# Latent attention, mixture of experts, gated recurrence and quantised FFN layers

A Trainium2 kernel in raw Bass, and a series of changes to it. Each change is traced through the code, then its result is given.

The kernel keeps a residual `X` of 16 token tiles of 128 rows in SBUF and runs several layers over it, phase by phase, with `phase_end` placing an all-engine barrier and clearing the semaphores. In the first attention phase the tensor engine makes latents, keys and fused weights in PSUM, and ACT and DVE copy them out, many as high parts and low remainders, so that fp32-like products are built from three matmuls. Each head then follows a Python list `plan`, in which scores, transposed probabilities, values, query projections and query turns of different positions are interleaved, after a lead that prepares the first positions. PE fills `pS`, `pT`, `pO` and `pQ`; ACT does the exponentials and high parts, DVE the maxima and low parts, GpSimd the rotary step. Counting semaphores order everything, and `done` subtracts what the lead or the head before has already counted.

## The inputs

The reference program's inputs, by name, type and shape:

~~~text
L0_attn_hidden_states: float32 [1, 2048, 256]
L0_attn_w_qa: float32 [192, 256]
L0_attn_q_a_ln_w: float32 [192]
L0_attn_w_qb: float32 [3072, 192]
L0_attn_w_kva: float32 [128, 256]
L0_attn_kv_a_ln_w: float32 [64]
L0_attn_w_kvb: float32 [4096, 64]
L0_attn_w_o: float32 [256, 2048]
L0_ffn_gate_weight: float32 [8, 256]
L0_ffn_gate_w: float32 [8, 176, 256]
L0_ffn_up_w: float32 [8, 176, 256]
L0_ffn_down_w: float32 [8, 256, 176]
L0_ffn_sh_gate_w: float32 [352, 256]
L0_ffn_sh_up_w: float32 [352, 256]
L0_ffn_sh_down_w: float32 [256, 352]
L1_attn_W_in: float32 [256, 256]
L1_attn_b_in: float32 [256]
L1_attn_W_gate: float32 [256, 256]
L1_attn_b_gate: float32 [256]
L1_attn_forget_lambda: float32 [256]
L1_ffn_wq_gate: int32 [704, 256]
L1_ffn_s_gate: float32 [704]
L1_ffn_wq_up: int32 [704, 256]
L1_ffn_s_up: float32 [704]
L1_ffn_wq_down: int32 [256, 704]
L1_ffn_s_down: float32 [256]
~~~

## The kernel

This version passes the check below. Parts that the changes do not touch are left out, as marked.

~~~python
from contextlib import ExitStack
import numpy as np
import concourse.bass as bass
from concourse import mybir
F32 = mybir.dt.float32
F32R = mybir.dt.float32r
BF16 = mybir.dt.bfloat16
F16 = mybir.dt.float16
I32 = mybir.dt.int32
ALU = mybir.AluOpType
ACT = mybir.ActivationFunctionType
AX = mybir.AxisListType
P = 128
T = 2048
D = 256
KD = D // P
NT = T // P
BT = 512
NB = T // BT
TPB = BT // P
H, QL, KVL, DN, DR, DV = 16, 192, 64, 128, 64, 128
DQ = KVL + DR
LAT = QL + KVL + DR
SCALE = float(DN + DR) ** -0.5
LN_EPS, RMS_EPS = 1e-5, 1e-6
MASKED = -1e30
NE, FE, FS = 8, 176, 352
FR = NE * FE
FM = FR + FS
NFM = -(-FM // P)
FQ = 704
NFQ = -(-FQ // P)
ZERO_POINT = 128.0
LRU_C = 8.0
LOG1P_TERMS = 9
class Chain:
    def __init__(self, eng, sem):
        self.eng, self.sem, self.n = eng, sem, 0
    def inc(self, ins):
        self.n += 1
        ins.then_inc(self.sem, 1)
    def wait(self):
        self.eng.wait_ge(self.sem, self.n)
def f(ap):
    return ap.bitcast(F32)
def build(nc, x, w_lat, w_qn, w_qpe, w_kn, w_v, w_o, q_ln, kv_ln, cos2, sin2, gw, wg, wu, wd, sel,
          l_in, l_gate, l_b, l_lam, qg, qu, qd, sg, su, sd, out):
    with ExitStack() as whole:
        sems = {}
        def sem(name):
            if name not in sems:
                sems[name] = whole.enter_context(nc.semaphore(name))
            return sems[name]
        used = {}
        def own(name):
            used[name] = used.get(name, 0) + 1
            return f"{name}_{used[name]}"
        def sb(ctx, name, shape, dt=F32):
            return ctx.enter_context(nc.sbuf_tensor(own(name), shape, dt))
        def ps(ctx, name, shape, dt=F32):
            return ctx.enter_context(nc.psum_tensor(own(name), shape, dt))
        def phase_end():
            nums = sorted(s.num for s in sems.values())
            nc.all_engine_barrier(sems_to_clear=range(nums[0], nums[-1] + 1))
        for name in ("dma_x", "dma_w", "dma_w2", "dma_w3", "dma_out", "gp", "dv", "ac", "a1", "a2", "a3", "a4", "p1", "p2", "p3", "p4", "p5",
                     "v1", "v2", "v3", "v4", "v5", "v6", "g1", "g2", "g3", "projected", "q_copied", "roped", "q_turned", "q_hi", "q_lo",
                     "scored", "maximum", "exped", "p_turned", "p_hi", "p_lo", "valued", "o_out"):
            sem(name)
        X = sb(whole, "X", [P, NT, D])
        ident = sb(whole, "ident", [P, P])
        identb = sb(whole, "identb", [P, P], BF16)
        maskb = sb(whole, "maskb", [P, P], BF16)
        mhalf = sb(whole, "mhalf", [P, NT * 2])
        stats = sb(whole, "stats", [P, NT, 6])
        mv = sb(whole, "mv", [P, NT, 2])
        rs = sb(whole, "rs", [P, NT])
        nmr = sb(whole, "nmr", [P, NT])
        def pool_rsqrt(pool, ch, dst, src, eps, scale=1.0):
            ch.inc(pool.tensor_scalar(dst, src, scale, eps, ALU.mult, ALU.add))
            ch.wait()
            return pool.tensor_tensor(dst, dst, mhalf[:, 0:dst.shape[1]], ALU.pow)
        def add_normed(dve, ch, t, y, tmp, varied="v2", read="v5"):
            ch.inc(dve.bn_stats(stats[:, t, :], y))
# ... lines 84 to 92 left out
        with ExitStack() as att:
# ... lines 94 to 105 left out
            with ExitStack() as pre:
# ... lines 107 to 128 left out
                with nc.Block() as block:
                    @block.sync
                    def _(sp):
                        for g in range(4):
                            sp.dma_start(X[:, 4 * g:4 * g + 4, :], x[:, 4 * g:4 * g + 4, :]).then_inc(sem("dma_x"), 16)
                        sp.dma_start(wl[:], w_lat).then_inc(sem("dma_w"), 16)
                        sp.dma_start(cs[:], cos2).then_inc(sem("dma_w2"), 16)
                        sp.dma_start(sn[:], sin2).then_inc(sem("dma_w2"), 16)
                    @block.scalar
                    def _(act):
# ... lines 139 to 146 left out
                        act.dma_start(wv[:], w_v).then_inc(w3, 16)
                        act.dma_start(wo[:], w_o).then_inc(w3, 16)
                        for t in range(NT):
                            b = t % 2
                            act.wait_ge(sem("p1"), t + 1)
                            if t >= 2:
                                act.wait_ge(sem("p2"), t - 1)
                            act.activation(xnT[:, b], pt[b][:, 0:D].rearrange("p (k n) -> p k n", k=KD), ACT.Copy).then_inc(sem("a1"), 1)
                            act.wait_ge(sem("p2"), t + 1)
                            if t:
                                act.wait_ge(sem("a2"), t)
                            act.activation(junk[:], pl[b][:, 0:QL], ACT.Square, accum_out=ss[:, t, 0:1]).then_inc(sem("ac"), 1)
                            act.wait_ge(sem("ac"), t + 1)
                            act.activation(junk[:, 0:KVL], pl[b][:, QL:QL + KVL], ACT.Square,
                                           accum_out=ss[:, t, 1:2]).then_inc(sem("a2"), 1)
                        for j in range(H // 2):
                            act.wait_ge(sem("p5"), j + 1)
                            act.activation(Wvo_hi[0:64, j], pa[j % 2][0:64, 0:D], ACT.Copy).then_inc(sem("a3"), 1)
                            act.activation(Wvo_hi[64:128, j], pa[j % 2][64:128, D:2 * D], ACT.Copy).then_inc(sem("a3"), 1)
                    @block.gpsimd
                    def _(pool):
# ... lines 168 to 190 left out
                        for t in range(NT):
                            if t + 1 < NT:
                                deviation(t + 1)
                            pool.wait_ge(sem("a2"), t + 1)
                            ch.inc(pool.tensor_scalar(rr[:, t, 0:1], ss[:, t, 0:1], 1.0 / QL, RMS_EPS, ALU.mult, ALU.add))
                            ch.inc(pool.tensor_scalar(rr[:, t, 1:2], ss[:, t, 1:2], 1.0 / KVL, RMS_EPS, ALU.mult, ALU.add))
# ... lines 197 to 199 left out
                    def _(dve):
                        ch = Chain(dve, sem("dv"))
                        def normed(t):
# ... lines 203 to 207 left out
                            if t >= 2:
                                dve.wait_ge(sem("p1"), t - 1)
                            dve.tensor_scalar(xn[:, t % 2, :], X[:, t, :], mv[:, t, 0:1], rs[:, t:t + 1],
                                              ALU.subtract, ALU.mult).then_inc(sem("v2"), 1)
                        normed(0)
                        for t in range(NT):
# ... lines 214 to 219 left out
                            if t >= 2:
                                dve.wait_ge(sem("p3"), t - 1)
                            L, N = pl[b], latn[:, b]
                            dve.tensor_scalar(N[:, 0:QL], L[:, 0:QL], rr[:, t, 0:1], None, ALU.mult)
# ... lines 224 to 231 left out
                            ch.inc(dve.tensor_tensor(lat[:, b, DR:2 * DR], kp, cs[:, t, :], ALU.mult))
                            dve.tensor_copy(c_hi[:, t, 0:KVL], N[:, QL:QL + KVL]).then_inc(sem("dv"), 1)
                            ch.n += 1
                            ch.wait()
                            dve.tensor_tensor(N[:, QL + KVL:LAT], lat[:, b, DR:2 * DR], r, ALU.add).then_inc(sem("v3"), 1)
                            ch.inc(dve.tensor_tensor(c_lo[:, t, 0:KVL], N[:, QL:QL + KVL], c_hi[:, t, 0:KVL], ALU.subtract))
                            dve.wait_ge(sem("p3"), t + 1)
                            sl = slice(t * P, (t + 1) * P)
                            dve.tensor_copy(cqT0[:, sl], pk[b][:, 0:P]).then_inc(sem("v4"), 1)
                            dve.tensor_copy(cqT1[:, sl], pk[b][0:64, P:2 * P]).then_inc(sem("v4"), 1)
                            ch.inc(dve.tensor_copy(kT_hi[:, sl], pk[b][:, 2 * P:3 * P]))
                            ch.wait()
                            dve.tensor_tensor(kT_lo[:, sl], pk[b][:, 2 * P:3 * P], f(kT_hi[:, sl]), ALU.subtract).then_inc(sem("v4"), 1)
                        dve.wait_ge(sem("dma_w3"), 16 * 9)
                        for w in (wk, wv):
                            dve.tensor_tensor(w[:], w[:], kln[:].unsqueeze(1).to_broadcast([P, H, KVL]), ALU.mult).then_inc(sem("v5"), 1)
                        q0 = Wq0[:, 0:H * DQ].rearrange("p (h d) -> p h d", h=H)
                        q1 = Wq1[:, 0:H * DQ].rearrange("p (h d) -> p h d", h=H)
                        dve.tensor_scalar(q0[:, :, KVL:DQ], wqp0[:], qln0[:], None, ALU.mult)
                        dve.tensor_scalar(q1[:, :, KVL:DQ], wqp1[:], qln1[:], None, ALU.mult)
                        for g in range(2):
                            dve.wait_ge(sem("p4"), g + 1)
                            h8 = slice(8 * g, 8 * g + 8)
                            dve.tensor_scalar(q0[:, h8, 0:KVL], pt[g][:].rearrange("p (h d) -> p h d", h=8), qln0[:], None, ALU.mult)
                            dve.tensor_scalar(q1[:, h8, 0:KVL], pl[g][0:64, :].rearrange("p (h d) -> p h d", h=8), qln1[:], None, ALU.mult)
                        for j in range(H // 2):
                            dve.wait_ge(sem("a3"), 2 * j + 2)
                            dve.tensor_tensor(Wvo_lo[0:64, j], pa[j % 2][0:64, 0:D], f(Wvo_hi[0:64, j]), ALU.subtract)
                            dve.tensor_tensor(Wvo_lo[64:128, j], pa[j % 2][64:128, D:2 * D], f(Wvo_hi[64:128, j]),
                                              ALU.subtract).then_inc(sem("v6"), 1)
                    @block.tensor
                    def _(pe):
                        def transposed(t):
                            if t == 0:
                                pe.wait_ge(sem("g3"), 1)
                            pe.wait_ge(sem("v2"), t + 1)
                            if t >= 2:
                                pe.wait_ge(sem("a1"), t - 1)
                            for k in range(KD):
                                m = pe.transpose(pt[t % 2][:, k * P:(k + 1) * P], xn[:, t % 2, k * P:(k + 1) * P], ident[:])
                            m.then_inc(sem("p1"), 1)
                        transposed(0)
                        pe.wait_ge(sem("dma_w"), 16)
                        for t in range(NT):
                            b = t % 2
                            if t + 1 < NT:
                                transposed(t + 1)
                            pe.wait_ge(sem("a1"), t + 1)
                            if t >= 2:
                                pe.wait_ge(sem("v3"), t - 1)
                                pe.wait_ge(sem("a2"), t - 1)
                            for k in range(KD):
                                m = pe.matmul(pl[b][:, 0:LAT], xnT[:, b, k, :], wl[:, k, :], start=(k == 0), stop=(k == KD - 1))
                            m.then_inc(sem("p2"), 1)
                            pe.wait_ge(sem("v3"), t + 1)
                            if t >= 2:
                                pe.wait_ge(sem("v4"), 3 * (t - 1))
                            N = latn[:, b]
                            pe.transpose(pk[b][:, 0:P], N[:, 0:P], ident[:])
                            pe.transpose(pk[b][0:64, P:2 * P], N[:, P:QL], ident[:])
                            pe.transpose(pk[b][:, 2 * P:3 * P], N[:, QL:LAT], ident[:]).then_inc(sem("p3"), 1)
                        pe.wait_ge(sem("v5"), 2)
                        pe.wait_ge(sem("v4"), 3 * NT)
                        for g in range(2):
                            for j in range(8):
                                h = 8 * g + j
                                pe.matmul(pt[g][:, j * 64:(j + 1) * 64], wqn[:, h, 0:P], wk[:, h, :], start=True, stop=True)
                                m = pe.matmul(pl[g][0:64, j * 64:(j + 1) * 64], wqn[:, h, P:QL], wk[:, h, :], start=True, stop=True)
                            m.then_inc(sem("p4"), 1)
                        for j in range(H // 2):
                            if j >= 2:
                                pe.wait_ge(sem("v6"), j - 1)
                            pair = wv[:, 2 * j:2 * j + 2, :]
                            pe.matmul(pa[j % 2][:, 0:D], pair, wo[:, 2 * j, :], start=True, stop=True)
                            pe.matmul(pa[j % 2][:, D:2 * D], pair, wo[:, 2 * j + 1, :], start=True, stop=True).then_inc(sem("p5"), 1)
                phase_end()
            O = sb(att, "O", [P, NT, H * KVL])
            with ExitStack() as loop:
                qs = sb(loop, "qs", [P, 4, DQ])
                qt = sb(loop, "qt", [P, 2, DR])
                qT_hi = sb(loop, "qT_hi", [P, 2, P], F32R)
                qT_lo = sb(loop, "qT_lo", [P, 2, P], F32R)
                pr = sb(loop, "pr", [P, 3, T])
                pT_hi = sb(loop, "pT_hi", [P, 4, BT], F16)
                pT_lo = sb(loop, "pT_lo", [P, 4, BT], F16)
                cmx = sb(loop, "cmx", [P, 2, 4])
                nmx = sb(loop, "nmx", [P, 4])
                rl = sb(loop, "rl", [P, 2])
                pS = [ps(loop, f"pS{b}", [P, BT]) for b in range(4)]
                pT = [ps(loop, f"pT{b}", [P, BT]) for b in range(2)]
                pO = ps(loop, "pO", [P, BT])
                pQ = ps(loop, "pQ", [P, BT])
                order = [t for k in range(NT // 2) for t in (NT - 1 - k, k)]
                tile_at = lambda p: order[p % NT]
                chunk = [(p, c, min(4, tile_at(p) + 1 - 4 * c)) for p in range(NT + 1) for c in range(tile_at(p) // 4 + 1)]
                first = [next(n for n, k in enumerate(chunk) if k[0] == p) for p in range(NT + 1)] + [len(chunk)]
                n_chunks = first[NT]
                LEAD = first[1]
                LAG = 2
                QLEAD = 3
                plan = []
                behind = 0
                for p in range(1, NT + 1):
                    n = first[p + 1] - first[p]
                    placed = False
                    for k in range(n):
                        plan.append(("scores", first[p] + k))
                        last = k == n - 1
                        if k == 0:
                            plan.append(("turn", p + 1))
                        for _ in range(min(n, 2) if last else int(k < n - 2)):
                            plan.append(("probs", behind))
                            if behind >= LAG:
                                plan.append(("values", behind - LAG))
                            behind += 1
                            if last and not placed:
                                placed = True
                                plan.append(("project", p + QLEAD))
                assert behind == n_chunks
                plan += [("values", n_chunks - LAG + k) for k in range(LAG)]
                def head(block, h, lead):
                    begun = {} if lead else {"projected": 1 + QLEAD, "q_copied": 1 + QLEAD, "roped": 1 + QLEAD, "q_turned": 2,
                                             "q_hi": 2, "q_lo": 2, "scored": LEAD, "maximum": 1}
                    def done(eng, name, item):
                        n = item + 1 - begun.get(name, 0)
                        if n > 0:
                            eng.wait_ge(sem(name), n)
                    @block.tensor
                    def _(pe):
                        def project(p):
                            turned = min(p - 1, max(1, p - QLEAD + 1))
                            if turned >= 0:
                                done(pe, "q_hi", turned)
                                done(pe, "q_lo", turned)
                            if p >= 1:
                                done(pe, "q_copied", p - 1)
                            t = tile_at(p)
                            sl = slice(t * P, (t + 1) * P)
                            ws = slice(0, DQ) if lead else bass.ds((h + p // NT) * DQ, DQ)
                            pe.matmul(pQ[:, 0:DQ], cqT0[:, sl], Wq0[:, ws], start=True, stop=False)
                            pe.matmul(pQ[:, 0:DQ], cqT1[:, sl], Wq1[:, ws], start=False, stop=True).then_inc(sem("projected"), 1)
                        def turn(p):
                            done(pe, "roped", p)
                            if p >= 2:
                                done(pe, "q_copied", p + QLEAD - 2)
                            pe.transpose(pQ[:, P:2 * P], qs[:, p % 4, :], ident[:]).then_inc(sem("q_turned"), 1)
                        def scores(at):
                            p, c, n = chunk[at]
                            if c == 0:
                                done(pe, "q_hi", p)
                                done(pe, "q_lo", p)
                            if at >= 4:
                                done(pe, "exped", at - 4)
                            w = max(256, n * P)
                            o, ks = pS[at % 4][:, 0:w], slice(c * BT, c * BT + w)
                            pe.matmul(o, qT_hi[:, p % 2], kT_hi[:, ks], start=True, stop=False)
                            pe.matmul(o, qT_hi[:, p % 2], kT_lo[:, ks], start=False, stop=False)
                            if c == tile_at(p) // 4:
                                pe.matmul(pS[at % 4][:, (n - 1) * P:n * P], identb[:], maskb[:], start=False, stop=False,
                                          skip_group_check=True)
                            pe.matmul(o, qT_lo[:, p % 2], kT_hi[:, ks], start=False, stop=True).then_inc(sem("scored"), 1)
                        def probs(at):
                            p, c, n = chunk[at]
# ... lines 395 to 430 left out
                    def _(act):
                        def q_out(p):
                            done(act, "projected", p)
                            if p >= 4:
                                done(act, "q_turned", p - 4)
                            act.activation(qs[:, p % 4], pQ[:, 0:DQ], ACT.Copy, scale=SCALE).then_inc(sem("q_copied"), 1)
                        def q_hi(p):
                            done(act, "q_turned", p)
                            act.activation(qT_hi[:, p % 2], pQ[:, P:2 * P], ACT.Copy).then_inc(sem("q_hi"), 1)
                        def exp(at):
                            p, c, n = chunk[at]
                            if c == 0:
                                done(act, "maximum", p)
                                if p >= 3:
                                    done(act, "p_turned", first[p - 2] - 1)
                            act.activation(pr[:, p % 3, c * BT:c * BT + n * P], pS[at % 4][:, 0:n * P], ACT.Exp,
                                           bias=nmx[:, p % 4:p % 4 + 1]).then_inc(sem("exped"), 1)
                        def p_hi(at):
                            n = chunk[at][2]
                            done(act, "p_turned", at)
                            if at >= 4:
                                done(act, "valued", at - 4)
                            act.activation(pT_hi[:, at % 4, 0:n * P], pT[at % 2][:, 0:n * P], ACT.Copy).then_inc(sem("p_hi"), 1)
# ... lines 454 to 459 left out
                            q_out(3)
                            return
                        exped = 0
                        scored = LEAD
                        for step, at in plan:
                            if step == "scores":
                                while exped <= at - 4:
                                    exp(exped)
                                    exped += 1
                                if at + 1 in first and at + 1 > scored:
                                    scored = at + 1
                            elif step == "turn":
                                q_hi(at)
                            elif step == "probs":
                                while exped <= at:
                                    exp(exped)
                                    exped += 1
                                p_hi(at)
                                for _ in range(1):
                                    if exped < min(scored, n_chunks):
                                        exp(exped)
                                        exped += 1
                            elif step == "project":
                                q_out(at)
                    @block.gpsimd
                    def _(pool):
                        ch = Chain(pool, sem("gp"))
                        for p in range(0, 1 + QLEAD) if lead else range(1 + QLEAD, NT + 1 + QLEAD):
                            done(pool, "q_copied", p)
                            q, r, t = qs[:, p % 4, KVL:DQ], qt[:, p % 2], tile_at(p)
                            ch.inc(pool.tensor_tensor(r[:, 0:32], q[:, 32:64], sn[:, t, 0:32], ALU.mult))
                            ch.inc(pool.tensor_tensor(r[:, 32:64], q[:, 0:32], sn[:, t, 32:64], ALU.mult))
                            ch.wait()
                            ch.inc(pool.tensor_tensor(q, q, cs[:, t, :], ALU.mult))
                            ch.wait()
                            pool.tensor_tensor(q, q, r, ALU.add).then_inc(sem("roped"), 1)
                    @block.vector
                    def _(dve):
                        ch = Chain(dve, sem("dv"))
                        def q_lo(p):
                            done(dve, "q_hi", p)
                            dve.tensor_tensor(qT_lo[:, p % 2], pQ[:, P:2 * P], f(qT_hi[:, p % 2]), ALU.subtract).then_inc(sem("q_lo"), 1)
                        def maximum(at):
                            p, c, n = chunk[at]
# ... lines 504 to 508 left out
                            if n_c == 1:
                                dve.tensor_reduce(whole_, pS[at % 4][:, 0:n * P], AX.X, ALU.max, negate=True).then_inc(sem("maximum"), 1)
                                return
                            ch.inc(dve.tensor_reduce(cmx[:, p % 2, c:c + 1], pS[at % 4][:, 0:n * P], AX.X, ALU.max))
                            if c == n_c - 1:
                                ch.wait()
                                dve.tensor_reduce(whole_, cmx[:, p % 2, 0:n_c], AX.X, ALU.max, negate=True).then_inc(sem("maximum"), 1)
                        def p_lo(at):
                            n = chunk[at][2]
                            done(dve, "p_hi", at)
                            dve.tensor_tensor(pT_lo[:, at % 4, 0:n * P], pT[at % 2][:, 0:n * P], pT_hi[:, at % 4, 0:n * P],
                                              ALU.subtract).then_inc(sem("p_lo"), 1)
                        def o_out(p):
                            done(dve, "valued", first[p + 1] - 1)
# ... lines 523 to 555 left out
            with ExitStack() as op:
# ... lines 557 to 561 left out
                with nc.Block() as block:
                    @block.tensor
                    def _(pe):
                        def turn(t):
                            for k in range(2):
                                if t >= 2:
                                    pe.wait_ge(sem("v1"), 2 * (t - 2) + k + 1)
                                for j in range(4):
                                    m = pe.transpose(pt[t % 2][k][:, j * P:(j + 1) * P], O[:, t, (4 * k + j) * P:(4 * k + j + 1) * P], ident[:])
                                m.then_inc(sem("p1"), 1)
                        turn(0)
                        for t in range(NT):
# ... lines 574 to 580 left out
                            for j in range(8):
                                for a, w in ((OT_hi, Wvo_hi), (OT_hi, Wvo_lo), (OT_lo, Wvo_hi)):
                                    m = pe.matmul(y, a[:, t % 2, j], w[:, j], start=(n == 0), stop=(n == 23))
                                    n += 1
                            m.then_inc(sem("p2"), 1)
                    @block.scalar
                    def _(act):
                        for t in range(NT):
                            for k in range(2):
                                act.wait_ge(sem("p1"), 2 * t + k + 1)
                                if t >= 2:
                                    act.wait_ge(sem("p2"), t - 1)
                                act.activation(OT_hi[:, t % 2, 4 * k:4 * k + 4], pt[t % 2][k][:].rearrange("p (j n) -> p j n", j=4),
                                               ACT.Copy).then_inc(sem("a1"), 1)
                    @block.gpsimd
                    def _(pool):
                        ch = Chain(pool, sem("gp"))
                        for t in range(NT):
                            pool.wait_ge(sem("v2"), t + 1)
                            pool_rsqrt(pool, ch, rs[:, t:t + 1], mv[:, t, 1:2], LN_EPS).then_inc(sem("g1"), 1)
                    @block.vector
                    def _(dve):
                        ch = Chain(dve, sem("dv"))
                        def split(t):
                            for k in range(2):
                                dve.wait_ge(sem("a1"), 2 * t + k + 1)
                                dve.tensor_tensor(OT_lo[:, t % 2, 4 * k:4 * k + 4], pt[t % 2][k][:].rearrange("p (j n) -> p j n", j=4),
                                                  f(OT_hi[:, t % 2, 4 * k:4 * k + 4]), ALU.subtract).then_inc(sem("v1"), 1)
                        split(0)
                        for t in range(NT):
                            if t + 1 < NT:
                                split(t + 1)
                            dve.wait_ge(sem("p2"), t + 1)
                            add_normed(dve, ch, t, py[t % 2][:, 0:D], tmp[:, t % 2])
                phase_end()
        def turned_norm(xT_hi, xT_lo):
            with ExitStack() as c:
                xn = sb(c, "xn", [P, 4, D])
                pt = [ps(c, f"pt{b}", [P, 512]) for b in range(4)]
                with nc.Block() as block:
                    @block.vector
                    def _(dve):
                        ch = Chain(dve, sem("dv"))
                        def centred(t):
                            dve.wait_ge(sem("g1"), t + 1)
                            if t >= 4:
                                dve.wait_ge(sem("p1"), t - 3)
                            dve.tensor_scalar(xn[:, t % 4, :], X[:, t, :], mv[:, t, 0:1], rs[:, t:t + 1],
                                              ALU.subtract, ALU.mult).then_inc(sem("v2"), 1)
                        def low(t):
                            dve.wait_ge(sem("a1"), t + 1)
                            sl = slice(t * P, (t + 1) * P)
                            dve.tensor_tensor(xT_lo[:, :, sl], pt[t % 4][:, 0:D].rearrange("p (k n) -> p k n", k=KD),
                                              f(xT_hi[:, :, sl]), ALU.subtract).then_inc(sem("v3"), 1)
                        for t in range(NT + 4):
                            if t < NT:
# ... lines 637 to 644 left out
                    def _(pool):
                        ch = Chain(pool, sem("gp"))
                        for t in range(NT):
                            pool.wait_ge(sem("v1"), t + 1)
                            pool_rsqrt(pool, ch, rs[:, t:t + 1], mv[:, t, 1:2], LN_EPS).then_inc(sem("g1"), 1)
                    @block.tensor
                    def _(pe):
                        for t in range(NT):
                            pe.wait_ge(sem("v2"), t + 1)
                            if t >= 4:
                                pe.wait_ge(sem("v3"), t - 3)
                            for k in range(KD):
                                m = pe.transpose(pt[t % 4][:, k * P:(k + 1) * P], xn[:, t % 4, k * P:(k + 1) * P], ident[:])
                            m.then_inc(sem("p1"), 1)
                    @block.scalar
                    def _(act):
                        for t in range(NT):
                            act.wait_ge(sem("p1"), t + 1)
                            act.activation(xT_hi[:, :, t * P:(t + 1) * P], pt[t % 4][:, 0:D].rearrange("p (k n) -> p k n", k=KD),
                                           ACT.Copy).then_inc(sem("a1"), 1)
                phase_end()
        def split_weights(parts):
            with ExitStack() as c:
                width = 1760
                raw = sb(c, "raw", [P, 2, width])
                with nc.Block() as block:
                    @block.sync
                    def _(sp):
                        for n, (src, hi, lo) in enumerate(parts):
                            if n >= 2:
                                sp.wait_ge(sem("v1"), n - 1)
                            rows, cols = hi.shape[0], hi.free_size()
                            dst = raw[0:rows, n % 2, 0:cols]
                            if len(src.shape) == 3:
                                dst = dst.rearrange("p (a b) -> p a b", a=src.shape[1])
                            sp.dma_start(dst, src).then_inc(sem("dma_w" if n % 2 == 0 else "dma_w2"), 16)
                    @block.scalar
                    def _(act):
                        for n, (src, hi, lo) in enumerate(parts):
                            act.wait_ge(sem("dma_w" if n % 2 == 0 else "dma_w2"), 16 * (n // 2 + 1))
                            rows, cols = hi.shape[0], hi.free_size()
                            r = raw[0:rows, n % 2, 0:cols]
                            if len(hi.shape) == 3:
                                r = r.rearrange("p (a b) -> p a b", a=hi.shape[1])
                            act.activation(hi, r, ACT.Copy).then_inc(sem("a1"), 1)
                    @block.vector
                    def _(dve):
                        for n, (src, hi, lo) in enumerate(parts):
                            dve.wait_ge(sem("a1"), n + 1)
                            rows, cols = hi.shape[0], hi.free_size()
                            r = raw[0:rows, n % 2, 0:cols]
                            if len(hi.shape) == 3:
                                r = r.rearrange("p (a b) -> p a b", a=hi.shape[1])
                            dve.tensor_tensor(lo, r, f(hi), ALU.subtract).then_inc(sem("v1"), 1)
                phase_end()
        def gated_ffn(xT, wg_, wu_, wd_, n_m, rows, n_routed=0, selb=None, wT=None, g_scale=None, u_scale=None, store=False):
            with ExitStack() as c:
# ... lines 702 to 711 left out
                N = NB * n_m
                def routed(n):
                    return n % n_m < n_routed
                def n_scaled(n):
                    return (n // n_m) * n_routed + min(n % n_m + 1, n_routed)
                with nc.Block() as block:
                    @block.tensor
                    def _(pe):
                        def up(n):
# ... lines 721 to 723 left out
                            if n >= 2:
                                pe.wait_ge(sem("a1"), n - 1)
                                pe.wait_ge(sem("v1"), n - 1)
                            for out_, w in ((pG[b], wg_), (pU[b], wu_)):
# ... lines 728 to 732 left out
                            if routed(n):
                                if n_scaled(n) > 2:
                                    pe.wait_ge(sem("v2"), n_scaled(n) - 2)
                                mm = pe.matmul(pW[(n_scaled(n) - 1) % 2][0:r, :], selb[:, fs], wT[:, ts], start=True, stop=True)
                            mm.then_inc(sem("p1"), 1)
                        def down(n):
                            tb, m = divmod(n, n_m)
# ... lines 740 to 787 left out
                    def _(pool):
                        ch = Chain(pool, sem("gp"))
                        for t in range(NT):
                            pool.wait_ge(sem("v4"), t + 1)
                            pool_rsqrt(pool, ch, rs[:, t:t + 1], mv[:, t, 1:2], LN_EPS).then_inc(sem("g1"), 1)
# ... lines 793 to 829 left out
                        def _(sp):
                            for tb in range(NB):
                                sp.wait_ge(sem("v6"), TPB * (tb + 1))
                                sp.dma_start(out[:, tb * TPB:(tb + 1) * TPB, :], X[:, tb * TPB:(tb + 1) * TPB, :]).then_inc(sem("dma_out"), 16)
                            sp.wait_ge(sem("dma_out"), 16 * NB)
                if not store:
                    phase_end()
        with ExitStack() as moe:
# ... lines 838 to 851 left out
            with ExitStack() as c:
                self32 = sb(c, "self32", [3 * NE, FR])
                lgT = sb(c, "lgT", [NE, T])
                L = sb(c, "L", [P, NT, NE])
                S = sb(c, "S", [P, NT, NE])
                M = sb(c, "M", [P, NT, NE])
                R = sb(c, "R", [P, NT, NE])
                small = sb(c, "small", [P, 3, NT])
                G = sb(c, "G", [P, 2, NT, 4])
# ... lines 861 to 868 left out
                    def _(sp):
                        sp.dma_start(self32[:], sel).then_inc(sem("dma_w"), 16)
                        sp.wait_ge(sem("gp"), 1)
                        sp.dma_start(gwr[:, :, 0:NE], gw).then_inc(sem("dma_w2"), 16)
                    @block.gpsimd
                    def _(pool):
                        pool.memset(gwr[:], 0.0).then_inc(sem("gp"), 1)
                        pool.memset(tri[:], 1.0).then_inc(sem("gp"), 1)
                        pool.wait_ge(sem("gp"), 2)
                        pool.affine_select(out=tri[:], in_=tri[:], compare_op=ALU.is_gt, fill=0.0, base=0,
                                           pattern=[[1, NE], [-1, NE]], channel_multiplier=0).then_inc(sem("g1"), 1)
                        pool.wait_ge(sem("dma_w"), 16)
                        pool.tensor_copy(selb[:], self32[:]).then_inc(sem("g2"), 1)
                    @block.scalar
                    def _(act):
                        act.wait_ge(sem("dma_w2"), 16)
                        act.activation(gw_[0][:], gwr[:], ACT.Copy).then_inc(sem("a1"), 1)
                        for tb in range(NB):
                            act.wait_ge(sem("p1"), tb + 1)
                            act.activation(lgT[:, tb * BT:(tb + 1) * BT], pg[tb % 2][0:NE, :], ACT.Copy).then_inc(sem("a2"), 1)
                        act.wait_ge(sem("v2"), 1)
                        act.activation(S[:], S[:], ACT.Exp).then_inc(sem("a3"), 1)
                        for b in range(2):
                            act.wait_ge(sem("p3"), b + 1)
                            act.activation(wT[:, b * 1024:(b + 1) * 1024], pw[b][0:3 * NE, :], ACT.Copy).then_inc(sem("a4"), 1)
                    @block.tensor
                    def _(pe):
                        pe.wait_ge(sem("v1"), 1)
                        for tb in range(NB):
                            if tb >= 2:
                                pe.wait_ge(sem("a2"), tb - 1)
                            q = 0
                            for k in range(KD):
                                for i, j in ((0, 0), (0, 1), (1, 0)):
                                    mm = pe.matmul(pg[tb % 2][:], gw_[i][:, k, :], xT[j][:, k, tb * BT:(tb + 1) * BT], start=(q == 0), stop=(q == 5))
                                    q += 1
                            mm.then_inc(sem("p1"), 1)
                        pe.wait_ge(sem("a2"), NB)
                        for t in range(NT):
                            mm = pe.transpose(pr_[:, t * NE:(t + 1) * NE], lgT[:, t * P:(t + 1) * P], ident[0:NE, 0:NE])
                        mm.then_inc(sem("p2"), 1)
                        pe.wait_ge(sem("v3"), 1)
                        for b in range(2):
                            for t in range(8):
                                mm = pe.transpose(pw[b][0:3 * NE, t * P:(t + 1) * P], w3[:, 8 * b + t, :], identb[:])
                            mm.then_inc(sem("p3"), 1)
# ... lines 915 to 979 left out
                    def _(sp):
                        sp.dma_start(lb[:], l_b).then_inc(sem("dma_w"), 16)
                        sp.dma_start(lam[:], l_lam).then_inc(sem("dma_w"), 16)
# ... lines 983 to 1004 left out
                    def _(act):
                        act.wait_ge(sem("dma_w"), 32)
                        act.wait_ge(sem("v3"), 1)
                        act.activation(z[:, 0, :], z[:, 1, :], ACT.Exp, scale=-1.0).then_inc(sem("a2"), 1)
                        for n, (tb, e, w) in enumerate(gates):
                            act.wait_ge(sem("p1"), n + 1)
                            dst = (si, al)[w][:, e, tb * BT:(tb + 1) * BT]
                            act.activation(dst, pg[n % 4][:], ACT.Sigmoid, bias=lb[:, w, e:e + 1]).then_inc(sem("a1"), 1)
                        act.wait_ge(sem("v3"), 2)
                        act.wait_ge(sem("a1"), len(gates))
                        for e in range(KD):
                            act.activation(al[:, e, :], al[:, e, :], ACT.Exp, scale=z[:, 5, e:e + 1]).then_inc(sem("a3"), 1)
                        for e in range(KD):
                            act.wait_ge(sem("v1"), e + 1)
                            act.activation(be[:, e, :], be[:, e, :], ACT.Sqrt, bias=eps[:]).then_inc(sem("a4"), 1)
                    @block.gpsimd
                    def _(pool):
                        pool.memset(eps[:], 1e-6).then_inc(sem("g2"), 1)
                        ch = Chain(pool, sem("gp"))
                        for t in range(NT):
                            pool.wait_ge(sem("v4"), t + 1)
                            pool_rsqrt(pool, ch, rs[:, t:t + 1], mv[:, t, 1:2], LN_EPS).then_inc(sem("g1"), 1)
# ... lines 1027 to 1081 left out
                    def _(sp):
                        for r_, s_ in zip(raws, (qg, qu, qd)):
                            sp.dma_start(r_[:], s_).then_inc(sem("dma_w"), 16)
                        sp.dma_start(sdb[:], sd.partition_broadcast(P)).then_inc(sem("dma_w2"), 16)
                        sp.dma_start(scg[:], sg).then_inc(sem("dma_w2"), 16)
                        sp.dma_start(scu[:], su).then_inc(sem("dma_w2"), 16)
                    @block.vector
                    def _(dve):
                        dve.wait_ge(sem("dma_w"), 48)
                        dve.wait_ge(sem("dma_w2"), 48)
                        for k in range(3):
                            dve.tensor_scalar(w32[k][:], raws[k][:], -ZERO_POINT, None, ALU.add).then_inc(sem("v1"), 1)
                        dve.wait_ge(sem("v1"), 3)
                        dve.tensor_tensor(w32[2][:], w32[2][:], sdb[:].unsqueeze(1).to_broadcast([P, NFQ, D]), ALU.mult).then_inc(sem("v1"), 1)
                        for k, w in enumerate((qg_, qu_, qd_)):
                            dve.wait_ge(sem("a1"), k + 1)
                            dve.tensor_tensor(w[1][:], w32[k][:], f(w[0][:]), ALU.subtract)
                    @block.scalar
                    def _(act):
                        for k, w in enumerate((qg_, qu_, qd_)):
                            act.wait_ge(sem("v1"), 4 if k == 2 else k + 1)
                            act.activation(w[0][:], w32[k][:], ACT.Copy).then_inc(sem("a1"), 1)
# ... lines 1104 to 1106 left out
def kernel(**inputs):
# ... lines 1108 to 1120 left out
    sel = np.tile((unit[None, :] // FE == np.arange(NE)[:, None]).astype(np.float32), (3, 1))
# ... lines 1122 to 1153 left out
    aps = {k[3:]: nc.dram_tensor(k, v.shape, mybir.dt.from_np(v.dtype), kind="ExternalInput").ap() for k, v in arrays.items()}
    out = nc.dram_tensor("out", (P, NT, D), F32, kind="ExternalOutput").ap()
# ... lines 1156 to 1159 left out
~~~

## The check

Each version is built for the chip and then run in the instruction-level simulator with its race detector on. The run must end, and the outputs must be finite and agree with the reference within bounds. A version can fail by a data race (a PSUM bank conflict among them), a semaphore race, a deadlock, NaN or inf, wrong values, a read of memory that it has not written, or a refusal by the build. The simulator fills memory that was never written with NaN and refuses most reads of bytes that still belong to an earlier tile.

## Change 1, to the kernel above

~~~diff
--- before.py
+++ after.py
@@ -333,20 +333,17 @@
                 behind = 0
                 for p in range(1, NT + 1):
                     n = first[p + 1] - first[p]
-                    placed = False
                     for k in range(n):
                         plan.append(("scores", first[p] + k))
                         last = k == n - 1
-                        if k == 0:
+                        if last:
                             plan.append(("turn", p + 1))
                         for _ in range(min(n, 2) if last else int(k < n - 2)):
                             plan.append(("probs", behind))
                             if behind >= LAG:
                                 plan.append(("values", behind - LAG))
                             behind += 1
-                            if last and not placed:
-                                placed = True
-                                plan.append(("project", p + QLEAD))
+                    plan.append(("project", p + QLEAD))
                 assert behind == n_chunks
                 plan += [("values", n_chunks - LAG + k) for k in range(LAG)]
                 def head(block, h, lead):
@@ -359,7 +356,7 @@
                     @block.tensor
                     def _(pe):
                         def project(p):
-                            turned = min(p - 1, max(1, p - QLEAD + 1))
+                            turned = p - QLEAD + 1 if p > QLEAD else p - 1
                             if turned >= 0:
                                 done(pe, "q_hi", turned)
                                 done(pe, "q_lo", turned)
@@ -372,8 +369,8 @@
                             pe.matmul(pQ[:, 0:DQ], cqT1[:, sl], Wq1[:, ws], start=False, stop=True).then_inc(sem("projected"), 1)
                         def turn(p):
                             done(pe, "roped", p)
-                            if p >= 2:
-                                done(pe, "q_copied", p + QLEAD - 2)
+                            if p >= 1:
+                                done(pe, "q_copied", p + QLEAD - 1 if p > 1 else p)
                             pe.transpose(pQ[:, P:2 * P], qs[:, p % 4, :], ident[:]).then_inc(sem("q_turned"), 1)
                         def scores(at):
                             p, c, n = chunk[at]
@@ -475,7 +472,7 @@
                                     exp(exped)
                                     exped += 1
                                 p_hi(at)
-                                for _ in range(1):
+                                for _ in range(2):
                                     if exped < min(scored, n_chunks):
                                         exp(exped)
                                         exped += 1
~~~

The change issues each position's `turn` after its last scores and its `project` at the end, lets ACT run up to two exps ahead, and rewrites the waits in `project` and `turn`. Two things are to be checked: whether every `q_hi` and `q_lo` that `project` awaits belongs to a `turn` already issued, and whether every `q_copied` that `turn` awaits belongs to a `project` already issued.

The lead runs with an empty `begun`. The later heads' `begun` holds `"projected": 1 + QLEAD` and `"q_hi": 2`, so the lead projects positions 0 to 3 but turns only 0 and 1; the first turn in `plan` is 2. For project(3), `turned = p - QLEAD + 1 if p > QLEAD else p - 1` takes the second arm and gives 2. `done(pe, "q_hi", turned)` then asks for three q_hi in a lead that makes two.

The third is ACT's q_hi(2), a step of `plan`. ACT ends its lead with `q_out(3)` before it returns, and q_out(3) waits for a fourth `projected`. Only project(3) supplies that, and it stands behind PE's wait. PE waits for ACT and ACT for PE.

`turn` holds a second fault. At position p, turn(p + 1) now awaits q_copied(p + 3), while project(p + 3) follows it in `plan`; turn(2) would wait for q_out(4), whose project(4) PE has not issued. The lead comes before `plan`, so project(3) stops the kernel first.

Verdict: it deadlocks.

Result: the version deadlocked.

~~~text
DeadlockException: Deadlock detected!
simulate(): machine quiescent with 15 timeline(s) still parked — deadlock:
  Core 0: PE waits for ACT, ACT waits for PE.
  The program has branches, so an instruction said to be still to come may never run.
  Core 0: PE is stuck at I-1163 (EventSemaphore, just before kernel.py:368): q_hi (Sem130) is 2 and must be >= 3. ACT I-2396 (Activation, kernel.
~~~

## Change 2, to the kernel above

~~~diff
--- before.py
+++ after.py
@@ -256,8 +256,8 @@
                             dve.tensor_scalar(q1[:, h8, 0:KVL], pl[g][0:64, :].rearrange("p (h d) -> p h d", h=8), qln1[:], None, ALU.mult)
                         for j in range(H // 2):
                             dve.wait_ge(sem("a3"), 2 * j + 2)
-                            dve.tensor_tensor(Wvo_lo[0:64, j], pa[j % 2][0:64, 0:D], f(Wvo_hi[0:64, j]), ALU.subtract)
-                            dve.tensor_tensor(Wvo_lo[64:128, j], pa[j % 2][64:128, D:2 * D], f(Wvo_hi[64:128, j]),
+                            dve.tensor_tensor(Wvo_lo[0:64, j], pk[j % 2][0:64, 0:D], f(Wvo_hi[0:64, j]), ALU.subtract)
+                            dve.tensor_tensor(Wvo_lo[64:128, j], pk[j % 2][64:128, D:2 * D], f(Wvo_hi[64:128, j]),
                                               ALU.subtract).then_inc(sem("v6"), 1)
                     @block.tensor
                     def _(pe):
@@ -333,20 +333,17 @@
                 behind = 0
                 for p in range(1, NT + 1):
                     n = first[p + 1] - first[p]
-                    placed = False
                     for k in range(n):
                         plan.append(("scores", first[p] + k))
                         last = k == n - 1
-                        if k == 0:
+                        if last:
                             plan.append(("turn", p + 1))
                         for _ in range(min(n, 2) if last else int(k < n - 2)):
                             plan.append(("probs", behind))
                             if behind >= LAG:
                                 plan.append(("values", behind - LAG))
                             behind += 1
-                            if last and not placed:
-                                placed = True
-                                plan.append(("project", p + QLEAD))
+                    plan.append(("project", p + QLEAD))
                 assert behind == n_chunks
                 plan += [("values", n_chunks - LAG + k) for k in range(LAG)]
                 def head(block, h, lead):
@@ -475,7 +472,7 @@
                                     exp(exped)
                                     exped += 1
                                 p_hi(at)
-                                for _ in range(1):
+                                for _ in range(2):
                                     if exped < min(scored, n_chunks):
                                         exp(exped)
                                         exped += 1
~~~

The change makes the vector engine form `Wvo_lo` from `pk` instead of `pa`, and in the head plan moves `turn` and `project` later and lets ACT run two exps ahead. Two things are to be checked: whether `pk[j % 2]` holds the product from which `Wvo_hi` was rounded when `Wvo_lo` is formed, and whether the new plan order leaves every `q_copied` wait in `turn` satisfiable.

ACT rounds `Wvo_hi` from `pa[j % 2]`, which the matmuls of `p5` fill, and `a3` at 2j + 2 lets DVE proceed. DVE now subtracts from `pk[j % 2]`. The only printed writes of `pk` are three transposes per token: columns 0 to 127 on all partitions, 128 to 255 on partitions 0 to 63, and 256 to 383 on all.

At j = 0 the first subtraction reads `pk[0][0:64, 0:D]`, all of it written, though with token 14's transposed latents where the product should be. The second reads `pk[0][64:128, D:2 * D]`, columns 256 to 511. Columns 384 to 511 were never written, so this read is refused. A chip would subtract from the wrong numbers in both halves.

In the plan, turn(p + 1) after the last scores of position p awaits q_copied(p + 2). Its project(p + 2) closes position p - 1, and for p = 1 the copy of 3 is already counted in `begun`. Those waits can be met, but the weights' phase stops before any head.

Verdict: it reads memory that it has not written, or goes out of bounds.

Result: the version read memory that it had not written, or went out of bounds.

~~~text
RuntimeError: Attempt to read data for psum tensor pk0_1 (id: 5) accessed memory that's partially uninitialized
~~~

## Change 3, to the kernel above

~~~diff
--- before.py
+++ after.py
@@ -333,20 +333,17 @@
                 behind = 0
                 for p in range(1, NT + 1):
                     n = first[p + 1] - first[p]
-                    placed = False
                     for k in range(n):
                         plan.append(("scores", first[p] + k))
                         last = k == n - 1
-                        if k == 0:
+                        if last:
                             plan.append(("turn", p + 1))
                         for _ in range(min(n, 2) if last else int(k < n - 2)):
                             plan.append(("probs", behind))
                             if behind >= LAG:
                                 plan.append(("values", behind - LAG))
                             behind += 1
-                            if last and not placed:
-                                placed = True
-                                plan.append(("project", p + QLEAD))
+                    plan.append(("project", p + QLEAD))
                 assert behind == n_chunks
                 plan += [("values", n_chunks - LAG + k) for k in range(LAG)]
                 def head(block, h, lead):
@@ -475,7 +472,7 @@
                                     exp(exped)
                                     exped += 1
                                 p_hi(at)
-                                for _ in range(1):
+                                for _ in range(2):
                                     if exped < min(scored, n_chunks):
                                         exp(exped)
                                         exped += 1
~~~

The change issues `turn` after a position's last scores instead of its first, puts `project` at the position's end, and lets ACT run up to two exps after each `p_hi`. Two things are to be checked: whether every `maximum` and `p_turned` that an early `exp` awaits can arrive without a later ACT instruction, and whether `project` and `turn` never overwrite `pQ` columns still to be read.

`scored` starts at `LEAD`, 4, and rises to `first[p + 1]` only at the last scores of position p. The two trips after `p_hi(at)` stop at `min(scored, n_chunks)`, so an early exp belongs to a position whose scores all stand earlier in `plan` or before it. Taken in the order of `plan`, DVE's `q_lo` and `p_lo` up to that step wait on `q_hi` and `p_hi` that ACT has already issued, so they do not hold `maximum` back. The `p_turned` awaited is that of chunk `first[p - 2] - 1`. Position p opens with `first[p] - 4` probs placed, and positions p - 2 and p - 1 together hold 4 or 5 chunks, so chunks up to `first[p - 2] - 1` are among them, with their `p_hi`.

`project(p)` writes `pQ` columns 0 to 127 after `q_copied` of p - 1, their last reader. `turn(p)` writes columns 128 to 255, last read by q_hi(p - 1) and q_lo(p - 1). Ahead of it on PE, project(p + 1) has `turned` = p - 1 and waits for both. `turn(p)` itself awaits q_copied(p + 1), the newest projection, already issued.

Verdict: it passes the check.

Result: the version passed the check.
